# A change to a kernel

A Trainium2 kernel in raw Bass. Each change is traced through the code before it is run; then its result is given, and at the end why.

## The kernel

This version passes the check below. Parts that the changes do not touch are left out, as marked.

~~~python
from contextlib import ExitStack
import concourse.bass as bass
from concourse import mybir
F32 = mybir.dt.float32
F32R = mybir.dt.float32r
ALU = mybir.AluOpType
ACT = mybir.ActivationFunctionType
AX_X = mybir.AxisListType.X
P = 128
BANK = 512
FIRST = 4
EPS = 1e-5
class SbufMap:
    def __init__(self, nc, offset):
        self.nc, self.at = nc, offset
    def tensor(self, name, shape, dtype=F32):
        size = 4
        for n in shape[1:]:
            size *= n
        got = self.nc.alloc_sbuf_tensor_at(name, shape, dtype, offset=self.at)
        self.at += (size + 31) // 32 * 32
        assert self.at <= self.nc.sbuf_usable_end, name
# ... lines 23 to 38 stand in the diff
    JB = L // P
    HALF = JB // 2
    SPLIT = 6
    NAT = JB - SPLIT
    QB = 4
    SB = P // QB
    LAG = 12
    LOW_LAG = 10
    HIGH_LAG = 9
    QUARTER_KEYS = ((0, 1), (1, 2), (2, 4), (4, 6))
    assert L == 2 * BANK and HALF * P == BANK
    place = SbufMap(nc, shared["loaded_at"])
    pb = [place.tensor(f"pb{b}", [P, QB * JB, HALF, SB]) for b in range(2)]
    hi = [[place.tensor(f"pt_hi{b}_{q}", [P, QB, hi_k - lo_k, P], F32R) for q, (lo_k, hi_k) in
           enumerate(QUARTER_KEYS)] for b in range(1)]
    top = SbufMap(nc, shared["top_at"])
    hi.append([(top if q < 3 else place).tensor(f"pt_hi1_{q}", [P, QB, hi_k - lo_k, P], F32R)
               for q, (lo_k, hi_k) in enumerate(QUARTER_KEYS)])
    assert place.at == shared["loaded_end"]
    pt, pt_lo = [], []
    for b in range(4):
        under = SbufMap(nc, place.at)
        pt.append(place.tensor(f"pt{b}", [P, QB, JB, P]))
        pt_lo.append(under.tensor(f"pt_lo{b}", [P, QB, JB, P], F32R))
    assert place.at == shared["first_at"]
    q_hi, q_lo, k_hi, k_lo = ([place.tensor(f"{name}0", [P, L], F32R)] for name in ("q_hi", "q_lo", "k_hi", "k_lo"))
    for name, tiles in (("q_hi", q_hi), ("q_lo", q_lo), ("k_hi", k_hi), ("k_lo", k_lo)):
        tiles.append(place.tensor(f"{name}1", [P, L], F32R))
    assert place.at == shared["nt_at"] + 4 * L * 4
    x_raw = place.tensor("x_raw", [P, L])
    k_raw = place.tensor("k_raw", [P, L])
    q32 = place.tensor("q32", [P, L])
    v_raw = place.tensor("v_raw", [P, SPLIT, P])
    stats = [place.tensor(f"stats{b}", [P, 12]) for b in range(2)]
    mean_var = [place.tensor(f"mean_var{b}", [P, 2]) for b in range(2)]
    var_scaled = [place.tensor(f"var_scaled{b}", [P, 1]) for b in range(2)]
# ... lines 75 to 77 left out
    assert place.at <= shared["nt_at"] + 8 * L * 4
    place = SbufMap(nc, shared["nt_at"] + 8 * L * 4)
# ... lines 80 to 82 left out
    x_half = place.tensor("x_half", [P, BANK])
    probs = [place.tensor(f"probs{b}", [P, L]) for b in range(2)]
    gain_row = place.tensor("gain_row", [P, BANK])
    att_out = [place.tensor(f"att_out{b}", [P, BANK]) for b in range(2)]
# ... lines 87 to 95 left out
    neg_max = place.tensor("neg_max", [P, JB])
    row_sum = [place.tensor(f"row_sum{b}", [P, JB]) for b in range(2)]
    inv_sum = [place.tensor(f"inv_sum{b}", [P, HALF]) for b in range(2)]
    gain = [place.tensor(f"gain{b}", [P, HALF]) for b in range(2)]
    assert place.at <= shared["top_at"]
    ident, minus_half = shared["ident"], shared["minus_half"]
    scores, attended = shared["scores"], shared["attended"]
    first_turned = shared["turned"]
# ... lines 104 to 112 left out
    s_scores, s_max, s_exp, s_blocks = sem("s_scores"), sem("s_max"), sem("s_exp"), sem("s_blocks")
# ... lines 114 to 130 left out
    def quarter_in(h, n, j, parity, lag):
        back = (j - lag) // JB
        at = (j - lag) % JB
        if isinstance(h, int) and h + back < 0 or isinstance(h, int) and h + back >= heads:
            return None
        return n + (j - lag), at // 4, at % 4, h + back, (parity + back) % 2
# ... lines 137 to 148 left out
    def sync(sp):
        def rows_of(h):
            return bass.ts(h, P)
# ... lines 152 to 169 left out
        def send_gain(h, half):
            sp.wait_ge(s_gain, h * 2 + half + 1)
            sp.dma_start(scratch[bass.ds(h * 2 + half, 1), :].rearrange("a (p j) -> (a p) j", p=P),
                          gain[half][:]).then_inc(s_gain_out[half], 16)
        def store_attended(h, b):
            sp.wait_ge(s_att_out, h * 2 + b + 1)
            sp.dma_start(att[rows_of(h), b * BANK:(b + 1) * BANK], att_out[b][:]).then_inc(s_att[b], 16)
        def load_own(t, b):
# ... lines 178 to 181 left out
            sp.dma_start(x_half[:], x[rows_of(t), b * BANK:(b + 1) * BANK]).then_inc(s_res_in, 16)
            sp.wait_ge(s_att[b], t * 16 + 16)
            sp.dma_start(own[:, b * BANK:(b + 1) * BANK], att[rows_of(t), b * BANK:(b + 1) * BANK]
                         ).then_inc(s_own_in, 16)
            sp.wait_ge(s_gain_out[b], 16 * FIRST)
            sp.dma_start(gain_row[:], scratch[bass.ds(t * 2 + b, 1), :].rearrange("a n -> (a n)")
# ... lines 188 to 194 left out
        def load_first(n, tiles):
            sp.wait_ge(s_scores, n)
            sp.wait_ge(s_own_free, 32 * FIRST + 16)
            for k in tiles:
                sp.dma_start(first_n[k][:], in_order[bass.ts(k, P), :]).then_inc(s_f_in[k], 16)
        def slot(h, n, parity, first, last, own_step=None):
            known = isinstance(h, int)
# ... lines 202 to 253 left out
    def gpsimd(pool):
# ... lines 255 to 274 left out
        def add_residual(t, b):
            half = own[:, b * BANK:(b + 1) * BANK]
            pool.wait_ge(s_scaled, t * 2 + (b + 1))
            pool.wait_ge(s_res_in, t * 32 + (b * 16 + 16))
            nc.gpsimd.tensor_tensor(half, half, x_half[:], ALU.add).then_inc(s_added, 1)
# ... lines 280 to 300 left out
        nc.gpsimd.memset(ident[:], 0.0).then_inc(s_const, 1)
        nc.gpsimd.memset(own[:], 0.0).then_inc(s_own_free, 16)
        pool.wait_ge(s_const, 3)
        nc.gpsimd.affine_select(out=ident[:], in_=ident[:], compare_op=ALU.not_equal, fill=1.0, base=0,
# ... lines 305 to 314 left out
    def take_attended(h, n, half, act):
        act.wait_ge(s_pv, n + 4 * half + 4)
        if not (isinstance(h, int) and h == 0):
            act.wait_ge(s_att[half], h * 16)
        nc.scalar.activation(att_out[half][:].rearrange("p (j a c) -> p a j c", j=HALF, c=SB),
                             attended[half][:].rearrange("p (a j c) -> p a j c", j=HALF, c=SB),
                             ACT.Copy).then_inc(s_att_out, 1)
    def scalar(act):
        def rows_of(h):
            return bass.ts(h, P)
        def high_probs(quarter):
# ... lines 326 to 330 left out
            if not (isinstance(head, int) and head < 1):
                act.wait_ge(s_pv, count - (JB - 1))
            nc.scalar.activation(hi[half][q][:], pt[2 * parity + half][:, :, slice(*QUARTER_KEYS[q]), :],
                                 ACT.Copy).then_inc(s_pthi, 1)
# ... lines 335 to 344 left out
        def exps(s, j, b):
            act.wait_ge(s_max, s + 1)
            if not (isinstance(s, int) and s < 2):
                act.wait_ge(s_blocks, s - 1)
            nc.scalar.activation(probs[j % 2][:], scores[j % 2][:], ACT.Exp, bias=neg_max[:, j:j + 1],
                                 accum_out=row_sum[b][:, j:j + 1]).then_inc(s_exp, 1)
        def queries(h, b):
            act.wait_ge(s_qshift, h + 1)
            if not (isinstance(h, int) and h == 0):
# ... lines 354 to 356 left out
        def high_queries(h, n, b):
            act.wait_ge(s_q32, h + 1)
            if not (isinstance(h, int) and h < 2):
                act.wait_ge(s_scores, n - JB)
            nc.scalar.activation(q_hi[b][:], q32[:], ACT.Copy).then_inc(s_qhi, 1)
        def high_keys(h, n, b):
            act.wait_ge(s_k_in, h * 16 + 16)
            if not (isinstance(h, int) and h < 2):
                act.wait_ge(s_scores, n - JB)
            nc.scalar.activation(k_hi[b][:], k_raw[:], ACT.Copy).then_inc(s_khi, 1)
        def high_values(h, n, b):
            act.wait_ge(s_v_in, h * 16 + 16)
            if not (isinstance(h, int) and h < 2):
                act.wait_ge(s_pv, n - JB)
            nc.scalar.activation(v_hi[b][:], v_raw[:, 0:SPLIT, :], ACT.Copy).then_inc(s_vhi, 1)
        def gains(h, half):
            act.wait_ge(s_inv, h * 2 + half + 1)
            if not (isinstance(h, int) and h == 0):
# ... lines 375 to 377 left out
            nc.scalar.activation(gain[half][:], inv_sum[half][:], ACT.Copy, scale=gamma_col[:]).then_inc(s_gain, 1)
# ... lines 379 to 384 left out
        def slot(h, n, parity, first, last, own_step=None):
            known = isinstance(h, int)
# ... lines 387 to 422 left out
        def first_high(u):
            act.wait_ge(s_turn, u + 1)
            nc.scalar.activation(shared["nt_hi"][first_place(u)], first_turned[u % 2], ACT.Copy).then_inc(s_hi, 1)
# ... lines 426 to 440 left out
    def tensor(pe):
        mm = nc.tensor.matmul
        def score_products(s, j, h, b):
            if not (isinstance(s, int) and s < 2):
                pe.wait_ge(s_exp, s - 1)
            queries = slice(j * P, (j + 1) * P)
            for i, (q, k) in enumerate(((q_hi, k_hi), (q_hi, k_lo), (q_lo, k_hi))):
# ... lines 448 to 454 left out
                for c in range(2):
                    last = mm(scores[j % 2][:, c * BANK:(c + 1) * BANK], q[b][:, queries],
                              k[b][:, c * BANK:(c + 1) * BANK], start=(i == 0), stop=(i == 2))
            last.then_inc(s_scores, 1)
        def attended_products(quarter):
# ... lines 460 to 462 left out
            at = 2 * b + half
            if isinstance(h, int) and h == heads - 1 and half == 1:
# ... lines 465 to 470 left out
            if q == 0:
# ... lines 472 to 474 left out
                if not (isinstance(h, int) and h == 0):
                    pe.wait_ge(s_att_out, h * 2 + half - 1)
            first_key, end_key = QUARTER_KEYS[q]
            for key in range(first_key, end_key):
                for i in range(3):
                    v = v_lo if i == 2 else v_hi
                    moved = pt_lo[at][:, :, key, :] if i == 1 else hi[half][q][:, :, key - first_key, :]
                    ins = mm(attended[half][:], v[b][:, key, :], moved, start=(q == 0 and i == 0),
                             stop=(key == SPLIT - 1 and i == 2))
            if q < NAT:
                ins = mm(attended[half][:], v_nat[b][:, q, :], pt[at][:, :, SPLIT + q, :], start=False, stop=False)
            ins.then_inc(s_pv, 1)
        def turn_first(u):
# ... lines 488 to 490 left out
            for i in range(4):
                block = u % 2 * 4 + i
                ins = pe.transpose(first_turned[u % 2][:, i, :], first_n[u // 2][:, block * P:(block + 1) * P],
                                   ident[:])
            ins.then_inc(s_turn, 1)
# ... lines 496 to 509 left out
    def vector(dve):
        def maxima(s, j):
            dve.wait_ge(s_scores, s + 1)
            nc.vector.tensor_reduce(neg_max[:, j:j + 1], scores[j % 2][:], AX_X, ALU.max,
                                    negate=True).then_inc(s_max, 1)
        def blocks(t, j, h):
            half = j // HALF
            dve.wait_ge(s_exp, t + 1)
            if j % HALF == 0 and not (isinstance(h, int) and h == 0):
                dve.wait_ge(s_gather[half], h * GATHERS)
            nc.vector.transpose(pb[half][:, :, j % HALF, :], probs[j % 2][:]).then_inc(s_blocks, 1)
        def statistics(h, b, c):
            if c == 0:
                dve.wait_ge(s_x_in, h * 16 + 16)
            nc.vector.bn_stats(stats[b][:, 6 * c:6 * c + 6],
                               x_raw[:, c * BANK:(c + 1) * BANK]).then_inc(s_stat, 1)
        def variance(h, b):
# ... lines 527 to 529 left out
            nc.vector.tensor_scalar(var_scaled[b][:], mean_var[b][:, 1:2], EPS, float(P),
                                    ALU.add, ALU.mult).then_inc(s_var, 1)
        def inverse_sums(h, half, b):
            if not (isinstance(h, int) and h == 0):
                dve.wait_ge(s_gain, h * 2 + half - 1)
            nc.vector.reciprocal(inv_sum[half][:], row_sum[b][:, half * HALF:(half + 1) * HALF]).then_inc(s_inv, 1)
        def scale_own(t, b):
            dve.wait_ge(s_own_in, t * 32 + (b * 16 + 16))
            dve.wait_ge(s_gain_in, t * 32 + (b * 16 + 16))
            half = own[:, b * BANK:(b + 1) * BANK].rearrange("p (j a c) -> p a j c", j=HALF, c=SB)
            nc.vector.tensor_tensor(half, half, gain_row[:].rearrange("p (a c j) -> p a j c", j=HALF, c=SB),
                                    ALU.mult).then_inc(s_scaled, 1)
        def own_statistics(t, b):
            dve.wait_ge(s_added, t * 2 + (b + 1))
            nc.vector.bn_stats(own_stats[:, 6 * b:6 * b + 6], own[:, b * BANK:(b + 1) * BANK]).then_inc(s_own_stat, 1)
        def own_variance(t):
# ... lines 546 to 548 left out
            nc.vector.tensor_scalar(own_var_eps[:], own_mean_var[:, 1:2], EPS, None, ALU.add).then_inc(s_own_var, 1)
# ... lines 550 to 557 left out
        def low_first(u):
            dve.wait_ge(s_hi, u + 1)
            at = first_place(u)
            nc.vector.tensor_tensor(shared["nt_lo"][at], first_turned[u % 2], as_f32(shared["nt_hi"][at]),
# ... lines 562 to 590 left out
        statistics(0, 0, 0)
        statistics(0, 0, 1)
        dve.wait_ge(s_stat, 2)
        variance(0, 0)
        low_queries(0, 0)
        h, n = over_heads(dve, slot)
        blocks(n - 1, JB - 1, h - 1)
        inverse_sums(h - 1, 1, 1)
        dve.wait_ge(s_vlo, h)
        for u in range(2 * FIRST):
            if u == 6:
                low_probs_end(1)
            if u == 7:
                low_probs_end(3)
            low_first(u)
    return sync, gpsimd, scalar, tensor, vector, scalar_end
def mixture(nc, sem, x, att, x1, scratch, alphas, shared, out):
    rows, D = x1.shape
    tiles = rows // P
    GT = BANK // P
    groups = tiles // GT
    KB = D // P
    E = shared["w2_raw"].shape[2]
    KR = shared["v_hi"].shape[2]
    RB = KR // P
    assert D == 2 * BANK and KR == BANK and RB == 4 and GT == FIRST and KB == 2 * GT
    w1_raw, w1_hi, w1_lo = shared["w1_raw"], shared["w1_hi"], shared["w1_lo"]
    v_raw, v_hi, v_lo = shared["v_raw"], shared["v_hi"], shared["v_lo"]
    u_raw, u_hi, u_lo = shared["u_raw"], shared["u_hi"], shared["u_lo"]
    w2_both = shared["w2_both"]
    w2_raw, b1_col, b2_row = shared["w2_raw"], shared["b1_col"], shared["b2_row"]
    place = SbufMap(nc, shared["end"])
    home = shared["first_n"]
    away = home[2:] + home[:2]
    nt_hi, nt_lo = shared["nt_hi"], shared["nt_lo"]
# ... lines 626 to 636 stand in the diff
    gain_wide = [lent.tensor("gain_wide0", [P, D])]
    x_wide = [lent.tensor("x_wide0", [P, D])]
# ... lines 639 to 645 stand in the diff
    x_wide.append(top_lent.tensor("x_wide1", [P, D]))
    assert top.at == top_lent.at
    ident, minus_half = shared["ident"], shared["minus_half"]
    stats = [place.tensor(f"stats2{b}", [P, 12]) for b in range(2)]
# ... lines 650 to 665 stand in the diff
    s_vuhi, s_vulo = sem("s_vuhi"), sem("s_vulo")
    s_gain_wide = [sem(f"s_gain_wide{b}") for b in range(2)]
    s_mult, s_sum = sem("s_mult"), sem("s_sum")
    s_xin, s_x1 = ([sem(f"{name}{b}") for b in range(2)] for name in ("s_xin", "s_x1"))
    s_x_wide = [sem(f"s_x_wide{b}") for b in range(2)]
    s_stat, s_stats, s_var, s_rstd, s_normed = (sem("s_stat2"), sem("s_stats2"), sem("s_var2"),
                                                sem("s_rstd"), sem("s_normed"))
# ... lines 673 to 683 stand in the diff
    s_v, s_gated = sem("s_v"), sem("s_gated")
    s_y, s_yadd = [sem(f"s_y{b}") for b in range(2)], sem("s_yadd")
    s_res, s_out = ([sem(f"{n}{b}") for b in range(4)] for n in ("s_res", "s_out"))
    def over_groups(eng, slot):
        slot(0, True, False)
        with eng.Fori(1, groups - 1) as g:
            slot(g, False, False)
        slot(groups - 1, False, True)
    LEAD = 2 * GT
    GATHERS = 4 * 16
    def gathered(k):
        return home[k][:].rearrange("p (a k c) -> p a k c", a=4, c=32)
    def tokens_of(nt, k):
        return nt[:, :, k * P:(k + 1) * P].rearrange("p k (a c) -> p a k c", c=32)
    cols = [slice(e * P, (e + 1) * P) for e in range(KB)]
    chunks = [(w1_raw[:, :, c], w1_hi[:, :, c], w1_lo[:, :, c]) for c in cols]
    chunks += [(v_raw[:, k:k + 2, :], v_hi[:, k:k + 2, :], v_lo[:, k:k + 2, :]) for k in range(0, KB, 2)]
    v_ready = len(chunks)
    chunks += [(u_raw[:, k, :], u_hi[:, k, :], u_lo[:, k, :]) for k in range(RB)]
    W1_AT = ((1, 2), (3, 4, 5), (6, 7), (), (), (), (), ())
    VU_AT = ((), (8,), (9,), (10, 11), (), (12, 13), (14, 15), ())
    def weights_loaded(eng, n):
        if n == 0:
            eng.wait_ge(shared["s_w1_low"], 16 * len(shared["w1_low_loads"]))
        if n in shared["w1_high_firsts"]:
            eng.wait_ge(shared["s_w1_high"][shared["w1_high_firsts"].index(n)], 16)
        if n == KB:
            eng.wait_ge(shared["s_v_all"], 16 * len(shared["v_loads"]))
        if n == v_ready:
            eng.wait_ge(s_u_in, 16)
    def sync(sp):
        def load(t, k):
            sp.dma_start(home[k][:], att[bass.ts(t, P), :]).then_inc(s_xin[k % 2], 16)
        def load_gain(t, g, k):
            if k >= 2:
                sp.wait_ge(s_mult, g * GT + (k - 1))
            sp.dma_start(gain_wide[k % 2][:], scratch[bass.ts(t, 2), :].rearrange("a n -> (a n)")
                         .partition_broadcast(P)).then_inc(s_gain_wide[k % 2], 16)
        def load_x(t, g, k):
            if k >= 2:
                sp.wait_ge(s_sum, g * GT + (k - 1))
            sp.dma_start(x_wide[k % 2][:], x[bass.ts(t, P), :]).then_inc(s_x_wide[k % 2], 16)
        def store_x1(t, g, k):
            sp.wait_ge(s_sum, g * GT + (k + 1))
            sp.dma_start(x1[bass.ts(t, P), :], home[k][:]).then_inc(s_x1[k % 2], 16)
        def load_residual(g, i):
            b = i % 4
            if i >= 4:
                sp.wait_ge(s_out[b], g * 32 + (i // 4) * 16)
            elif isinstance(g, int) and g == groups - 1:
                sp.wait_ge(s_out[b], g * 32)
            sp.dma_start(result[b][:], x1[bass.ts(g * GT + i // 2, P), i % 2 * BANK:(i % 2 + 1) * BANK]
                         ).then_inc(s_res[b], 16)
        def store(g, i):
            sp.wait_ge(s_yadd, g * (2 * GT) + (i + 1))
            sp.dma_start(out[bass.ts(g * GT + i // 2, P), i % 2 * BANK:(i % 2 + 1) * BANK],
                         result[i % 4][:]).then_inc(s_out[i % 4], 16)
        def gather(g, k):
            sp.wait_ge(s_squares, g * GT + (k + 1))
            for a in range(4):
                sp.dma_start(gathered(k)[:, a, :, :].rearrange("p k c -> p (k c)"),
# ... lines 745 to 751 stand in the diff
            elif r == 2 and not last:
                sp.wait_ge(s_sum, g * GT + 3)
            for e in range(2):
                sp.dma_start(alpha_wide[r][64 * e:64 * e + 64, :],
                             alphas[bass.ds(g * E + (2 * r + e), 1), :].rearrange("a n -> (a n)")
                             .partition_broadcast(64)).then_inc(s_wide[r], 16)
        def slot(g, first, last):
            if not last:
                t = g * GT + GT
                for k in range(2):
                    if first:
                        sp.wait_ge(s_turn, LEAD)
                    else:
                        sp.wait_ge(s_n_in[k + 2], g * GATHERS)
                    load(t + k, k)
                if first:
                    for s in shared["s_att"]:
                        sp.wait_ge(s, 16 * tiles)
                else:
                    sp.wait_ge(s_y[1], g * GT)
                for k in range(2):
                    if not first and k == 1:
                        for b in range(4):
                            sp.wait_ge(s_out[b], g * 32)
                    load_gain(t + k, g, k)
                    load_x(t + k, g, k)
                if first:
                    sp.dma_start(u_raw[:], shared["u_dram"]).then_inc(s_u_in, 16)
                store_x1(t, g, 0)
                load_x(t + 2, g, 2)
                load_gain(t + 2, g, 2)
                store_x1(t + 1, g, 1)
                load_x(t + 3, g, 3)
                load_gain(t + 3, g, 3)
                gather(g, 0)
# ... lines 787 to 840 left out
                for k in range(GT):
                    low_n(g, k)
        over_groups(pool, slot)
    def high_weights(n, act):
        raw, hi, lo = chunks[n]
        weights_loaded(act, n)
        nc.scalar.activation(hi, raw, ACT.Copy).then_inc(s_whi if n < KB else s_vuhi, 1)
    def scalar_first(act):
        act.wait_ge(shared["s_pre"], 16 * len(shared["loads"]))
        nc.scalar.activation(w2_both[:, :, 0:E], w2_raw[:], ACT.Copy).then_inc(s_w2, 1)
        act.wait_ge(shared["s_pv"], KB * (tiles - 1))
        high_weights(0, act)
    def scalar(act):
        def high_hidden(g, e):
            act.wait_ge(s_hidden, g * KB + (e + 1))
            if isinstance(g, int) and g == 0 and e == 0:
                act.wait_ge(shared["s_att_out"], 2 * tiles)
            if not (isinstance(g, int) and g == 0 and e < 2):
                act.wait_ge(s_route, g * KB + (e - 1))
            nc.scalar.activation(hidden[e % 2][:], work[e % 2], ACT.Relu,
                                 bias=b1_col[:, e:e + 1]).then_inc(s_relu, 1)
            act.wait_ge(s_relu, g * KB + (e + 1))
            nc.scalar.activation(ht_hi[e % 2][:], hidden[e % 2][:], ACT.Copy).then_inc(s_hhi, 1)
        def high_gated(g, r):
            act.wait_ge(s_gated, g * RB + (r + 1))
            nc.scalar.activation(gt_hi[:, r, :], gated[:, r, :], ACT.Copy).then_inc(s_ghi, 1)
        def high_n(g, k):
            if k == 0:
                act.wait_ge(s_v, g * RB + RB)
            act.wait_ge(s_n_in[k], g * GATHERS + GATHERS)
            nc.scalar.activation(tokens_of(nt_hi, k), gathered(k), ACT.Copy).then_inc(s_nhi, 1)
        def slot(g, first, last):
            for e in range(KB):
                if first:
                    for n in W1_AT[e] + VU_AT[e]:
# ... lines 876 to 886 stand in the diff
                for k in range(GT):
                    high_n(g, k)
        over_groups(act, slot)
    def tensor(pe):
        mm = nc.tensor.matmul
        def hidden_products(g, e):
            def product(k, i):
                if k == 0 and i == 0:
                    if e == 0 and isinstance(g, int) and g == 0:
                        pe.wait_ge(s_lo, LEAD)
                    elif e == 0:
                        pe.wait_ge(s_nlo, g * GT)
                    if isinstance(g, int) and g == 0:
                        pe.wait_ge(s_wlo, e + 1)
                    if e >= 2:
                        pe.wait_ge(s_relu, g * KB + (e - 1))
                    elif not (isinstance(g, int) and g == 0):
                        pe.wait_ge(s_gated, g * GT + (e - 1))
                w, n = ((w1_hi, nt_hi[:, k, :]), (w1_lo, nt_hi[:, k, :]), (w1_hi, nt_lo[:, k, :]))[i]
                ins = mm(work[e % 2], w[:, k, cols[e]], n, start=(k == 0 and i == 0),
                         stop=(k == KB - 1 and i == 2))
                if k == KB - 1 and i == 2:
                    ins.then_inc(s_hidden, 1)
            return [lambda k=k, i=i: product(k, i) for k in range(KB) for i in range(3)]
        def router_products(g, e):
            def product(i):
                if i == 0:
                    pe.wait_ge(s_hlo, g * KB + (e + 1))
# ... lines 915 to 937 stand in the diff
                    if isinstance(g, int) and g == 0 and r == 0:
                        pe.wait_ge(s_vulo, v_ready - KB)
                    if r >= 2:
                        pe.wait_ge(s_relu, g * KB + (KB + r - 3))
                w, n = ((v_hi, nt_hi[:, d, :]), (v_lo, nt_hi[:, d, :]), (v_hi, nt_lo[:, d, :]))[i]
                ins = mm(value_ps[r], w[:, d, r * P:(r + 1) * P], n, start=(d == 0 and i == 0),
                         stop=(d == KB - 1 and i == 2))
                if d == KB - 1 and i == 2:
                    ins.then_inc(s_v, 1)
            return [lambda d=d, i=i: product(d, i) for d in range(KB) for i in range(3)]
        def expert_products(g, k):
            def product(c, r, i):
                if k == 0 and c == 0 and i == 0:
                    pe.wait_ge(s_glo, g * RB + (r + 1))
                if r == 0 and i == 0:
                    if c == 0 and k == 0 and isinstance(g, int) and g == 0:
                        pe.wait_ge(s_vulo, len(chunks) - KB)
                    if not (isinstance(g, int) and g == 0 and k == 0):
                        pe.wait_ge(s_yadd, g * (2 * GT) + (2 * k + c - 1))
                w, u = ((gt_hi, u_hi), (gt_hi, u_lo), (gt_lo, u_hi))[i]
                ins = mm(y_ps[c], w[:, r, k * P:(k + 1) * P], u[:, r, c * BANK:(c + 1) * BANK],
                         start=(r == 0 and i == 0), stop=(r == RB - 1 and i == 2))
                if r == RB - 1 and i == 2:
                    ins.then_inc(s_y[c], 1)
            order = [(c, r) for c in range(2) for r in range(RB)]
            if k == 0:
                order = [(c, r) for c in range(2) for r in range(RB - 1)] + [(c, RB - 1) for c in range(2)]
            return [lambda c=c, r=r, i=i: product(c, r, i) for c, r in order for i in range(3)]
        def issue_all(functions):
            for issue in functions:
                issue()
        def slot(g, first, last):
            for e in range(KB):
# ... lines 971 to 985 stand in the diff
                issue_all(expert_products(g, k))
        over_groups(pe, slot)
    def low_weights(n, dve):
        raw, hi, lo = chunks[n]
        dve.wait_ge(s_whi, n + 1)
        nc.vector.tensor_tensor(lo, raw, as_f32(hi), ALU.subtract).then_inc(s_wlo, 1)
    def vector_first(dve):
        dve.wait_ge(s_w2, 1)
        nc.vector.tensor_tensor(w2_both[:, :, E:2 * E], w2_raw[:], as_f32(w2_both[:, :, 0:E]),
                                ALU.subtract).then_inc(s_w2, 1)
        low_weights(0, dve)
    def vector(dve):
        def scale_and_add(g, k):
            dve.wait_ge(s_xin[k % 2], g * 32 + (k // 2 * 16 + 16))
            dve.wait_ge(s_gain_wide[k % 2], g * 32 + (k // 2 * 16 + 16))
            halves = home[k][:].rearrange("p (h j q) -> p h j q", h=2, q=P)
            nc.vector.tensor_tensor(halves, halves, gain_wide[k % 2][:].rearrange("p (h q j) -> p h j q", h=2, q=P),
                                    ALU.mult).then_inc(s_mult, 1)
            dve.wait_ge(s_x_wide[k % 2], g * 32 + (k // 2 * 16 + 16))
            dve.wait_ge(s_mult, g * GT + (k + 1))
            nc.vector.tensor_tensor(home[k][:], home[k][:], x_wide[k % 2][:], ALU.add).then_inc(s_sum, 1)
        def statistics(g, k):
            dve.wait_ge(s_sum, g * GT + (k + 1))
            for c in range(2):
                nc.vector.bn_stats(stats[k % 2][:, 6 * c:6 * c + 6],
                                   home[k][:, c * BANK:(c + 1) * BANK]).then_inc(s_stat, 1)
        def variance(g, k, others=None):
            nc.vector.bn_aggr(mean_var[k][:], stats[k % 2][:]).then_inc(s_stats, 1)
            dve.wait_ge(s_stats, g * GT + (k + 1))
            if others is not None:
                dve.wait_ge(s_stat, others)
            nc.vector.tensor_scalar(var_eps[k][:], mean_var[k][:, 1:2], EPS, None, ALU.add).then_inc(s_var, 1)
        def normalise(g, k):
            dve.wait_ge(s_x1[k % 2], g * 32 + (k // 2 * 16 + 16))
            dve.wait_ge(s_rstd, g * GT + (k + 1))
            nc.vector.tensor_scalar(home[k][:], home[k][:], mean_var[k][:, 0:1], rstd[k][:],
                                    ALU.subtract, ALU.mult).then_inc(s_normed, 1)
        def turn_squares(g, k, first):
            dve.wait_ge(s_normed, g * GT + (k + 1))
            if k >= 2:
                dve.wait_ge(s_nlo, g * GT + (k - 1))
            elif not first:
                dve.wait_ge(s_nlo, g * GT)
            nc.vector.transpose(away[k][:].rearrange("p (m c) -> p m c", c=32), home[k][:]).then_inc(s_squares, 1)
        def low_hidden(g, e):
            dve.wait_ge(s_hhi, g * KB + (e + 1))
            nc.vector.tensor_tensor(ht_lo[e % 2][:], hidden[e % 2][:], as_f32(ht_hi[e % 2][:]),
                                    ALU.subtract).then_inc(s_hlo, 1)
        def low_gated(g, r):
            dve.wait_ge(s_ghi, g * RB + (r + 1))
# ... lines 1036 to 1058 stand in the diff
            nc.vector.tensor_tensor(gated[:, r, :], value_ps[r], alpha_wide[r][:], ALU.mult).then_inc(s_gated, 1)
        def add_residual(g, i):
            dve.wait_ge(s_y[i % 2], g * GT + (i // 2 + 1))
            dve.wait_ge(s_res[i % 4], g * 32 + (i // 4 * 16 + 16))
            nc.vector.tensor_tensor(result[i % 4][:], y_ps[i % 2], result[i % 4][:],
                                    ALU.add).then_inc(s_yadd, 1)
        def measure(g, k):
            statistics(g, k)
            dve.wait_ge(s_stat, g * (2 * GT) + (2 * k + 2))
        def hidden_stage(g, e):
            if e == 2:
                scale_and_add(g, 0)
            if e == 3:
                scale_and_add(g, 1)
                measure(g, 0)
            if e == 4:
                measure(g, 1)
                normalise(g, 0)
                turn_squares(g, 0, False)
            if e == 5:
                normalise(g, 1)
                turn_squares(g, 1, False)
            if e == 7:
                scale_and_add(g, 2)
        def first_hidden_stage(g, e):
            for n in W1_AT[e]:
                low_weights(n, dve)
            if e == 3:
                scale_and_add(g, 0)
            if e == 4:
                scale_and_add(g, 1)
                measure(g, 0)
            if e == 5:
                measure(g, 1)
                normalise(g, 0)
                turn_squares(g, 0, True)
# ... lines 1095 to 1133 left out
def cross_attention_and_mixture(nc, x, ctx, ctx_t, gamma, u_t, v_t, w1, b1_t, w2, b2, out):
    D, KR = v_t.shape
    E = w2.shape[1]
    KB, RB = D // P, KR // P
    att = nc.dram_tensor("attended_rows", tuple(x.shape), F32, kind="Internal").ap()
    x1 = nc.dram_tensor("x1", tuple(x.shape), F32, kind="Internal").ap()
    in_order = nc.dram_tensor("in_order", (BANK, D), F32, kind="Internal").ap()
    alphas = nc.dram_tensor("alphas", (x.shape[0] // BANK * E, BANK), F32, kind="Internal").ap()
    scratch = nc.dram_tensor("gains", (2 * x.shape[0] // P, BANK), F32, kind="Internal").ap()
    place = SbufMap(nc, (nc.sbuf_base + 31) // 32 * 32)
    shared = {
        "w2_raw": place.tensor("w2_raw", [P, KB, E]),
        "w2_both": place.tensor("w2_both", [P, KB, 2 * E], F32R),
        "b1_col": place.tensor("b1_col", [P, KB]),
        "b2_row": place.tensor("b2_row", [P, E]),
        "ident": place.tensor("ident", [P, P]),
# ... lines 1150 to 1152 left out
    def place_raw(name, blocks, width):
        low = SbufMap(nc, place.at)
        shared[name + "_raw"] = place.tensor(name + "_raw", [P, blocks, width])
        shared[name + "_lo"] = low.tensor(name + "_lo", [P, blocks, width], F32R)
    shared["loaded_at"] = place.at
    place_raw("w1", KB, D)
    place_raw("v", KB, KR)
    shared["loaded_end"] = place.at
    shared["w1_hi"] = place.tensor("w1_hi", [P, KB, D], F32R)
    place_raw("u", RB, D)
    shared["v_hi"] = place.tensor("v_hi", [P, KB, KR], F32R)
    shared["first_at"] = place.at
    shared["first_n_at"] = place.at
    shared["first_n"] = [place.tensor(f"first_n{k}", [P, D]) for k in range(FIRST)]
    shared["nt_at"] = place.at
    shared["nt_hi"] = place.tensor("nt_hi", [P, KB, BANK], F32R)
    shared["nt_lo"] = place.tensor("nt_lo", [P, KB, BANK], F32R)
    shared["u_hi"] = place.tensor("u_hi", [P, RB, D], F32R)
    shared["end"] = place.at
    shared["top_at"] = nc.sbuf_usable_end // 32 * 32 - 4 * BANK * 4
    w1_rows, v_rows = (a.rearrange("(k p) n -> p k n", p=P) for a in (w1, v_t))
    shared["loads"] = [(shared["w2_raw"][:], w2.rearrange("(k p) e -> p k e", p=P)),
                       (shared["b1_col"][:], b1_t),
                       (shared["b2_row"][:], b2.partition_broadcast(P))]
    shared["w1_low_loads"] = [(shared["w1_raw"][:, k, :], w1_rows[:, k, :]) for k in range(KB // 2)]
    bounds = (0, P, 3 * P, D)
    shared["w1_high_firsts"] = [lo // P for lo in bounds[:-1]]
    shared["w1_high_loads"] = [(shared["w1_raw"][:, KB // 2:, lo:hi], w1_rows[:, KB // 2:, lo:hi])
                               for lo, hi in zip(bounds, bounds[1:])]
    shared["v_loads"] = [(shared["v_raw"][:, k:k + 2, :], v_rows[:, k:k + 2, :]) for k in range(0, KB, 2)]
    shared["u_dram"] = u_t.rearrange("(k p) d -> p k d", p=P)
    with ExitStack() as stack:
        def sem(name):
            return stack.enter_context(nc.semaphore(name))
        def psum(name, shape):
            return stack.enter_context(nc.psum_tensor(name, shape, F32))
        for name in ("s_pre", "s_const", "s_pv", "s_att_out", "s_turn", "s_hi", "s_lo", "s_w1_low", "s_v_all"):
            shared[name] = sem(name)
        shared["s_att"] = [sem(f"s_att{b}") for b in range(2)]
        shared["s_w1_high"] = [sem(f"s_w1_high{k}") for k in range(len(shared["w1_high_loads"]))]
        scores = shared["scores"] = [psum(f"scores{b}", [P, 2 * BANK]) for b in range(2)]
        spare = [psum(f"spare{b}", [P, 4, P]) for b in range(2)]
        attended = shared["attended"] = [psum(f"attended{b}", [P, BANK]) for b in range(2)]
        halves = [slice(c * BANK, (c + 1) * BANK) for c in range(2)]
        shared["turned"] = [tile[:] for tile in spare]
# ... lines 1198 to 1204 stand in the diff
        block = stack.enter_context(nc.Block())
        @block.sync
        def _(sp):
            attention_parts[0](sp)
            mixture_parts[0](sp)
        @block.gpsimd
        def _(pool):
            attention_parts[1](pool)
            mixture_parts[1](pool)
        @block.scalar
        def _(act):
            attention_parts[2](act)
            scalar_first(act)
            scalar_end(act)
            mixture_parts[2](act)
        @block.tensor
        def _(pe):
            attention_parts[3](pe)
            mixture_parts[3](pe)
        @block.vector
        def _(dve):
            attention_parts[4](dve)
            vector_first(dve)
            mixture_parts[4](dve)
def kernel(**inputs):
    import numpy as np
    import concourse.bacc as bacc
    from concourse.bass_utils import run_bass_kernel_spmd
    x = np.asarray(inputs["x"])
    ctx = np.asarray(inputs["ctx_2048"])
    B, S, D = x.shape
    heads = B * S // P
    U, V = np.asarray(inputs["L0_ffn_U"]), np.asarray(inputs["L0_ffn_V"])
    experts, _, rank = U.shape
    ctx_t = ctx.reshape(heads, P, 2, 2, D // P, P // 4).transpose(0, 5, 3, 2, 4, 1)
# ... lines 1240 to 1261 left out
~~~

## The check

Each version is built for the chip and then run in the instruction-level simulator with its race detector on. The run must end, and the outputs must be finite and agree with the reference within bounds. A version can fail by a data race, a semaphore race, a deadlock, NaN or inf, wrong values, a read of memory that it has not written, or a refusal by the build. The simulator fills memory that was never written with NaN and refuses most reads of bytes that still belong to an earlier tile.

## Change 1, to the kernel above

~~~diff
--- before.py
+++ after.py
@@ -23,16 +23,6 @@
         return got
 def as_f32(tile):
     return tile.bitcast(F32)
-def interleave(big, small, lead, rate):
-    big, small = list(big), list(small)
-    order = big[:lead]
-    del big[:lead]
-    while big or small:
-        order += small[:rate]
-        del small[:rate]
-        order += big[:1]
-        del big[:1]
-    return order
 def attention(nc, sem, x, ctx, ctx_t, gamma, att, x1, in_order, scratch, shared):
     rows, L = x.shape
     heads = rows // P
@@ -626,11 +616,15 @@
     under, low_under = SbufMap(nc, place.at), SbufMap(nc, place.at)
     gated = under.tensor("gated", [P, RB, BANK])
     gt_lo = low_under.tensor("gt_lo", [P, RB, BANK], F32R)
+    SQ = BANK // 32
+    turned = SbufMap(nc, place.at)
+    alpha_t = turned.tensor("alpha_t", [32, BANK])
     ht_hi = [place.tensor(f"ht_hi{b}", [P, BANK], F32R) for b in range(2)]
     low, after = SbufMap(nc, place.at), SbufMap(nc, place.at)
     hidden = [place.tensor(f"hidden{b}", [P, BANK]) for b in range(2)]
     ht_lo = [low.tensor(f"ht_lo{b}", [P, BANK], F32R) for b in range(2)]
-    logits_t = after.tensor("logits_t", [2 * E, BANK])
+    logits_t = after.tensor("logits_t", [32, BANK])
+    logit_squares = after.tensor("logit_squares", [32, SQ, 32])
     assert place.at == under.at
     lent, wide = SbufMap(nc, place.at), SbufMap(nc, place.at + RB // 2 * BANK * 4)
     gt_hi = place.tensor("gt_hi", [P, RB, BANK], F32R)
@@ -639,7 +633,6 @@
     assert place.at == lent.at
     alpha_wide = [place.tensor(f"alpha_wide{r}", [P, BANK]) for r in range(2)]
     alpha_wide += [wide.tensor(f"alpha_wide{r}", [P, BANK]) for r in range(2, RB)]
-    alpha_t = place.tensor("alpha_t", [GT * E, P])
     top, top_lent = SbufMap(nc, shared["top_at"]), SbufMap(nc, shared["top_at"])
     result = [top.tensor(f"result{b}", [P, BANK]) for b in range(4)]
     gain_wide.append(top_lent.tensor("gain_wide1", [P, D]))
@@ -650,16 +643,12 @@
     mean_var = [place.tensor(f"mean_var2{k}", [P, 2]) for k in range(GT)]
     var_eps = [place.tensor(f"var_eps{k}", [P, 1]) for k in range(GT)]
     rstd = [place.tensor(f"rstd{k}", [P, 1]) for k in range(GT)]
-    logit_part = place.tensor("logit_part", [P, GT, E])
-    logits = place.tensor("logits", [P, GT, E])
-    centred = place.tensor("centred", [P, GT, E])
-    neg_max = place.tensor("neg_max2", [P, GT])
-    e_logits = place.tensor("e_logits", [P, GT, E])
-    e_sum = place.tensor("e_sum", [P, GT])
-    inv_sum = place.tensor("inv_sum2", [P, GT])
-    alpha = place.tensor("alpha", [P, GT, E])
+    logits = logit_squares[:, :, 0:E]
+    neg_max = place.tensor("neg_max2", [32, SQ])
+    e_sum = place.tensor("e_sum", [32, SQ])
+    inv_sum = place.tensor("inv_sum2", [32, SQ])
     assert place.at <= shared["top_at"]
-    work, lt_ps, l_ps, y_ps = (shared[name] for name in ("work", "lt_ps", "l_ps", "y_ps"))
+    work, lt_ps, y_ps = (shared[name] for name in ("work", "lt_ps", "y_ps"))
     value_ps = shared["spare"] + work
     s_u_in = sem("s_u_in")
     s_w2, s_whi, s_wlo = sem("s_w2"), sem("s_whi"), sem("s_wlo")
@@ -673,11 +662,11 @@
     s_turn, s_lo = shared["s_turn"], shared["s_lo"]
     s_squares, s_nhi, s_nlo = sem("s_squares"), sem("s_nhi"), sem("s_nlo")
     s_n_in = [sem(f"s_n_in{k}") for k in range(GT)]
-    s_at_turn, s_at, s_at_out = sem("s_at_turn"), sem("s_at"), sem("s_at_out")
+    s_at, s_at_out = sem("s_at"), sem("s_at_out")
     s_wide = [sem(f"s_wide{r}") for r in range(RB)]
     s_ghi, s_glo = sem("s_ghi"), sem("s_glo")
     s_hidden, s_hhi, s_relu, s_hlo = sem("s_hidden"), sem("s_hhi"), sem("s_relu"), sem("s_hlo")
-    s_route, s_lt_out, s_l = sem("s_route"), sem("s_lt_out"), sem("s_l")
+    s_route, s_lt_out, s_lsq = sem("s_route"), sem("s_lt_out"), sem("s_lsq")
     s_lpart, s_logits, s_negmax, s_centred, s_exp, s_esum, s_inv, s_alpha = (
         sem("s_lpart"), sem("s_logits"), sem("s_negmax"), sem("s_centred"), sem("s_exp2"), sem("s_esum"),
         sem("s_inv2"), sem("s_alpha"))
@@ -745,7 +734,7 @@
                              away[k][32 * a:32 * a + 32, :].rearrange("p (g n) -> p g n", g=4)).then_inc(s_n_in[k], 16)
         def store_alpha(g):
             sp.wait_ge(s_at, g + 1)
-            sp.dma_start(alphas[bass.ts(g, E), :].rearrange("e (k p) -> k e p", k=GT), alpha_t[:]).then_inc(s_at_out, 16)
+            sp.dma_start(alphas[bass.ts(g, E), :], alpha_t[0:E, :]).then_inc(s_at_out, 16)
         def spread_alpha(g, r, last):
             if r == 0:
                 sp.wait_ge(s_at_out, g * 16 + 16)
@@ -876,11 +865,9 @@
                         high_weights(n, act)
                 high_hidden(g, e)
             act.wait_ge(s_route, g * KB + KB)
-            nc.scalar.activation(logits_t[:], lt_ps[0:2 * E, :], ACT.Copy).then_inc(s_lt_out, 1)
+            nc.scalar.activation(logits_t[:], lt_ps[0:32, :], ACT.Copy).then_inc(s_lt_out, 1)
             act.wait_ge(s_centred, g + 1)
-            nc.scalar.activation(e_logits[:], centred[:], ACT.Exp).then_inc(s_exp, 1)
-            act.wait_ge(s_at_turn, g + 1)
-            nc.scalar.activation(alpha_t[:], lt_ps[0:GT * E, 0:P], ACT.Copy).then_inc(s_at, 1)
+            nc.scalar.activation(logits, logits, ACT.Exp).then_inc(s_exp, 1)
             for r in range(RB):
                 high_gated(g, r)
             if not last:
@@ -915,23 +902,13 @@
                     if e == 0 and isinstance(g, int) and g == 0:
                         pe.wait_ge(s_w2, 2)
                     elif e == 0:
-                        pe.wait_ge(s_at, g)
+                        pe.wait_ge(s_lt_out, g)
                     mm(lt_ps[0:2 * E, :], w2_both[:, e, :], ht_hi[e % 2][:], start=(e == 0),
                        stop=(e == KB - 1), skip_group_check=True)
                 else:
                     mm(lt_ps[0:E, :], w2_both[:, e, 0:E], ht_lo[e % 2][:], start=False,
                        stop=(e == KB - 1), skip_group_check=True).then_inc(s_route, 1)
             return [lambda i=i: product(i) for i in range(2)]
-        def turn_logits(g):
-            def turn(k):
-                ins = pe.transpose(l_ps[:, k, 0:2 * E], logits_t[:, k * P:(k + 1) * P],
-                                   ident[0:2 * E, 0:2 * E])
-                if k == GT - 1:
-                    ins.then_inc(s_l, 1)
-            return [lambda k=k: turn(k) for k in range(GT)]
-        def turn_alpha(g):
-            pe.wait_ge(s_alpha, g + 1)
-            pe.transpose(lt_ps[0:GT * E, 0:P], alpha[:].rearrange("p k e -> p (k e)"), ident[:]).then_inc(s_at_turn, 1)
         def value_products(g, r):
             def product(d, i):
                 if d == 0 and i == 0:
@@ -971,15 +948,8 @@
                 big = hidden_products(g, e)
                 issue_all(big[:18] + (router_products(g, e - 1) if e else []) + big[18:])
             big = value_products(g, 0)
-            issue_all(big[:12] + router_products(g, KB - 1) + big[12:20])
-            pe.wait_ge(s_lt_out, g + 1)
-            if not (isinstance(g, int) and g == 0):
-                pe.wait_ge(s_logits, g)
-            issue_all(interleave(big[20:], turn_logits(g), 1, 2))
-            big = value_products(g, 1)
-            issue_all(big[:16])
-            turn_alpha(g)
-            issue_all(big[16:])
+            issue_all(big[:12] + router_products(g, KB - 1) + big[12:])
+            issue_all(value_products(g, 1))
             for r in range(2, RB):
                 issue_all(value_products(g, r))
             for k in range(GT):
@@ -1036,23 +1006,27 @@
             nc.vector.tensor_tensor(gt_lo[:, r, :], gated[:, r, :], as_f32(gt_hi[:, r, :]),
                                     ALU.subtract).then_inc(s_glo, 1)
         def softmax(g):
-            dve.wait_ge(s_l, g + 1)
-            nc.vector.tensor_tensor(logit_part[:], l_ps[:, :, 0:E], b2_row[:].unsqueeze(1).to_broadcast([P, GT, E]),
-                                    ALU.add).then_inc(s_lpart, 1)
+            dve.wait_ge(s_lt_out, g + 1)
+            nc.vector.transpose(logit_squares[:].rearrange("p m c -> p (m c)"), logits_t[:]).then_inc(s_lsq, 1)
+            dve.wait_ge(s_lsq, g + 1)
+            nc.vector.tensor_tensor(logits, logit_squares[:, :, 0:E],
+                                    b2_row[0:32, :].unsqueeze(1).to_broadcast([32, SQ, E]), ALU.add).then_inc(s_lpart, 1)
             dve.wait_ge(s_lpart, g + 1)
-            nc.vector.tensor_tensor(logits[:], l_ps[:, :, E:2 * E], logit_part[:], ALU.add).then_inc(s_logits, 1)
+            nc.vector.tensor_tensor(logits, logit_squares[:, :, E:2 * E], logits, ALU.add).then_inc(s_logits, 1)
             dve.wait_ge(s_logits, g + 1)
-            nc.vector.tensor_reduce(neg_max[:], logits[:], AX_X, ALU.max, negate=True).then_inc(s_negmax, 1)
+            nc.vector.tensor_reduce(neg_max[:], logits, AX_X, ALU.max, negate=True).then_inc(s_negmax, 1)
             dve.wait_ge(s_negmax, g + 1)
-            nc.vector.tensor_tensor(centred[:], logits[:], neg_max[:].unsqueeze(2).to_broadcast([P, GT, E]),
+            nc.vector.tensor_tensor(logits, logits, neg_max[:].unsqueeze(2).to_broadcast([32, SQ, E]),
                                     ALU.add).then_inc(s_centred, 1)
             dve.wait_ge(s_exp, g + 1)
-            nc.vector.tensor_reduce(e_sum[:], e_logits[:], AX_X, ALU.add).then_inc(s_esum, 1)
+            nc.vector.tensor_reduce(e_sum[:], logits, AX_X, ALU.add).then_inc(s_esum, 1)
             dve.wait_ge(s_esum, g + 1)
             nc.vector.reciprocal(inv_sum[:], e_sum[:]).then_inc(s_inv, 1)
             dve.wait_ge(s_inv, g + 1)
-            nc.vector.tensor_tensor(alpha[:], e_logits[:], inv_sum[:].unsqueeze(2).to_broadcast([P, GT, E]),
+            nc.vector.tensor_tensor(logits, logits, inv_sum[:].unsqueeze(2).to_broadcast([32, SQ, E]),
                                     ALU.mult).then_inc(s_alpha, 1)
+            dve.wait_ge(s_alpha, g + 1)
+            nc.vector.transpose(alpha_t[:], logit_squares[:].rearrange("p m c -> p (m c)")).then_inc(s_at, 1)
         def gate(g, r):
             dve.wait_ge(s_v, g * RB + (r + 1))
             dve.wait_ge(s_wide[r], g * 32 + 32)
@@ -1198,7 +1172,6 @@
         shared["spare"] = [tile[:].rearrange("p k n -> p (k n)") for tile in spare]
         shared["work"] = [scores[1][:, half] for half in halves]
         shared["lt_ps"] = scores[0][:, halves[0]]
-        shared["l_ps"] = scores[0][:, halves[1]].rearrange("p (i n) -> p i n", n=P)
         shared["y_ps"] = [tile[:] for tile in attended]
         *attention_parts, scalar_end = attention(nc, sem, x, ctx, ctx_t, gamma, att, x1, in_order, scratch, shared)
         *mixture_parts, scalar_first, vector_first = mixture(nc, sem, x, att, x1, scratch, alphas, shared, out)
~~~

### Trace

1. The diff, hunk by hunk.
- `interleave` is removed.
- New `SQ = BANK // 32` = 16. `alpha_t` [32, 512] is placed by `turned` at the start of `ht_hi`. `logits_t` becomes [32, 512], and `logit_squares` [32, 16, 32] follows it in `after`.
- The old `alpha_t` leaves `place`.
- The small softmax tiles go. `logits` becomes the view `logit_squares[:, :, 0:E]`. `neg_max`, `e_sum` and `inv_sum` become [32, 16]. `l_ps` is dropped.
- `s_at_turn` goes, and `s_l` becomes `s_lsq`.
- `store_alpha` reads `alpha_t[0:E, :]`.
- ScalarE copies `lt_ps[0:32, :]` instead of `lt_ps[0:2 * E, :]`, runs Exp in place, and loses the `alpha_t` copy.
- The router's wait at e == 0 moves from `s_at` to `s_lt_out`. `turn_logits` and `turn_alpha` are removed.
- The TensorE slot loses the transposes and the waits on `s_lt_out`, `s_logits` and `s_alpha`.
- `softmax` gains two VectorE transposes and works in place.
- `shared["l_ps"]` is removed.

2. The value of E. It comes from `w2.shape[1]` and is not printed. `spread_alpha` reads row `g * E + (2 * r + e)` for r in 0..3 and e in 0..1, which is rows 0..7 per group, so E = 8 fits. Then 2E = 16 and the old `alpha_t` had GT·E = 32 partitions.

3. Layout. Call `under.at` A, and count 2048 bytes per [·, 512] fp32 row.
- `ht_hi0` is at A, `ht_hi1` at A+2048, `hidden0`/`ht_lo0` at A+4096, `hidden1`/`ht_lo1` at A+6144.
- `gated` and `gt_lo` span A..A+8192, one 2048-byte slice per r.
- `alpha_t` covers A..A+2048, over `ht_hi0` and `gated[:, 0, :]`.
- `logits_t` covers A+4096..A+6144.
- `logit_squares` is 16·32·4 = 2048 bytes at A+6144..A+8192, over `hidden1` and `gated[:, 3, :]`.
- `place.at == under.at` is untouched, and `place` shrinks, so the `top_at` assert holds.

4. Does the widened copy read PSUM that nothing wrote? The router writes only `lt_ps[0:2 * E, :]` and `lt_ps[0:E, :]`, partitions 0..15. The copy now takes partitions 0..31. `lt_ps` is `scores[0][:, halves[0]]`, and `score_products` wrote `scores[j % 2][:, c * BANK:(c + 1) * BANK]` on all 128 partitions during attention, under the same tensor. The Trainium skill, PSUM — Partial Sum Buffer, states that a first matmul clears bits and not data, and that unwritten bytes of the region stay readable with their old values. Partitions 16..31 therefore hold finite attention scores in every group g = 0 to last.

5. Is that read ordered after the attention writes? The copy waits `s_route >= g * KB + KB`, which is 8 for g = 0. The same page states that matmuls start and complete in program order, so the router matmul that raises `s_route` finishes after the score matmuls.

6. Where the stale rows go. The Trainium skill, VectorE: DVE Perf Modes, gives the VectorE transpose as independent 32×32 blocks. So `logit_squares[p, m, c] = logits_t[c, 32m + p]`. Columns 0..7 hold the high part, 8..15 the low part, 16..31 the stale scores. The arithmetic touches only `0:E` and `E:2 * E`. The second transpose gives `alpha_t[c, 32m + p] = logit_squares[p, m, c]`, and the store takes rows 0..7. The result is `alphas[g*8 + e, token]` with token = 32m + p. The old store wrote token = 128k + p, also natural order. The stale data stops in `alpha_t` rows 16..31.

7. Operands.
- Both transposes are SBUF to SBUF, [32, 512] fp32, both dimensions multiples of 32.
- All two-input operations start at partition 0, including `b2_row[0:32, :]`, so no quadrant mismatch arises.
- No VectorE instruction in `softmax` reads PSUM now.
- The first add is in place element by element. The second reads columns 8..15 and 0..7 and writes 0..7, with no partial overlap.

8. Chain inside `softmax`, for g = 0, 1 and last, every count g+1: `s_lt_out` → transpose → `s_lsq` → add → `s_lpart` → add → `s_logits` → max → `s_negmax` → centre → `s_centred` → ScalarE Exp → `s_exp` → sum → `s_esum` → reciprocal → `s_inv` → multiply → `s_alpha` → transpose → `s_at`. Each semaphore has one increment per group, and every read has its wait directly before it. No step waits on TensorE beyond `s_route`, so no cycle forms.

9. Are the overwritten bytes free when `softmax` writes them?
- `logit_squares` lands on `hidden1`/`ht_lo1`. The last reader is the router matmul for e = 7, which itself increments `s_route` to 8g+8. The copy waits for it, and the transpose waits for the copy through `s_lt_out`.
- ScalarE's read of `hidden1` precedes it through `s_hhi` → `s_hlo` → router.
- `alpha_t` lands on `ht_hi0`, last read by the router at e = 6, complete before e = 7 by matmul order.

10. Do the `gated` writes wait for the new tenants to be read?
- `gate(g, 0)` writes A..A+2048, where the store DMA reads `alpha_t`. It waits `s_wide[0] >= 32g + 32`. `spread_alpha` at r == 0 waits `s_at_out >= g * 16 + 16`, the store's full count, before issuing. That closes it: 16 then 32 for g = 0, 32 then 64 for g = 1.
- `gate(g, 2)` and `gate(g, 3)` overwrite `logits_t` and `logit_squares`, last read by the two transposes. `store_alpha` waits `s_at >= g + 1` on the sync sequencer, the spreads need its completion, and each gate waits its own `s_wide[r]`. The call order of the spreads is in the left-out lines.

11. Next group. The Relu into `hidden[e % 2]` waits `s_hidden`, whose matmuls follow the expert products that waited `s_glo` up to 4g+4, so after all gates and both transposes. The `ht_hi0` write follows the same chain and so comes after the store of `alpha_t`.

12. Removed waits.
- The router's `s_at` wait guarded `lt_ps` against the old ScalarE read. The only reader left is the copy, and `pe.wait_ge(s_lt_out, g)` covers it: 1 for g = 1.
- `s_logits` guarded `l_ps`, which is gone.
- `s_lt_out` and `s_alpha` on TensorE served the removed transposes.
- While ScalarE reads the `lt_ps` bank, the value products write `spare` and `work`, which are other banks.
- `turn_alpha` tied later value products to `s_alpha`. `value_ps[2]` and `value_ps[3]` keep `s_relu >= g * KB + (KB + r - 3)`, 7 and 8 for g = 0. `value_ps[0]` and `value_ps[1]` are read by the previous group's gates, which precede the expert products through `s_ghi` and `s_glo`.
- ScalarE's `high_gated` writes `gt_hi` after `s_gated`, unaffected by the lost `s_at_turn` wait.

13. Weighing. No printed line shows an unordered pair, a cycle or a wrong index. The riskiest new access is the copy of `lt_ps[0:32, :]`, closed by the full-partition matmul in `score_products` and by the store reading only `alpha_t[0:E, :]`. Second is `alpha_t` over `gated[:, 0, :]`, closed by `sp.wait_ge(s_at_out, g * 16 + 16)`. The remaining risk lies in the aliased names and in E being inferred. The version is expected to pass.

Verdict before the run: it passes the check (chance of passing: 77 in 100).

### Result

The version passed the check. It also gave the right result on a Trainium2 chip.

## Why change 1 passed

A near version read memory that it had not written, or went out of bounds:

~~~text
RuntimeError: Attempt to read data for sbuf tensor logits_t_151 (id: 108) accessed memory that's potentially conflicting with
  - ht_lo0_149 (line 20, 
~~~

From that version to this one:

~~~diff
--- before.py
+++ after.py
@@ -620,5 +620,4 @@
     turned = SbufMap(nc, place.at)
     alpha_t = turned.tensor("alpha_t", [32, BANK])
-    alpha_squares = turned.tensor("alpha_squares", [32, SQ, 32])
     ht_hi = [place.tensor(f"ht_hi{b}", [P, BANK], F32R) for b in range(2)]
     low, after = SbufMap(nc, place.at), SbufMap(nc, place.at)
@@ -645,5 +644,5 @@
     var_eps = [place.tensor(f"var_eps{k}", [P, 1]) for k in range(GT)]
     rstd = [place.tensor(f"rstd{k}", [P, 1]) for k in range(GT)]
-    logits = place.tensor("logits", [32, SQ, E])
+    logits = logit_squares[:, :, 0:E]
     neg_max = place.tensor("neg_max2", [32, SQ])
     e_sum = place.tensor("e_sum", [32, SQ])
@@ -867,7 +866,7 @@
                 high_hidden(g, e)
             act.wait_ge(s_route, g * KB + KB)
-            nc.scalar.activation(logits_t[0:2 * E, :], lt_ps[0:2 * E, :], ACT.Copy).then_inc(s_lt_out, 1)
+            nc.scalar.activation(logits_t[:], lt_ps[0:32, :], ACT.Copy).then_inc(s_lt_out, 1)
             act.wait_ge(s_centred, g + 1)
-            nc.scalar.activation(logits[:], logits[:], ACT.Exp).then_inc(s_exp, 1)
+            nc.scalar.activation(logits, logits, ACT.Exp).then_inc(s_exp, 1)
             for r in range(RB):
                 high_gated(g, r)
@@ -1011,22 +1010,22 @@
             nc.vector.transpose(logit_squares[:].rearrange("p m c -> p (m c)"), logits_t[:]).then_inc(s_lsq, 1)
             dve.wait_ge(s_lsq, g + 1)
-            nc.vector.tensor_tensor(logits[:], logit_squares[:, :, 0:E],
+            nc.vector.tensor_tensor(logits, logit_squares[:, :, 0:E],
                                     b2_row[0:32, :].unsqueeze(1).to_broadcast([32, SQ, E]), ALU.add).then_inc(s_lpart, 1)
             dve.wait_ge(s_lpart, g + 1)
-            nc.vector.tensor_tensor(logits[:], logit_squares[:, :, E:2 * E], logits[:], ALU.add).then_inc(s_logits, 1)
+            nc.vector.tensor_tensor(logits, logit_squares[:, :, E:2 * E], logits, ALU.add).then_inc(s_logits, 1)
             dve.wait_ge(s_logits, g + 1)
-            nc.vector.tensor_reduce(neg_max[:], logits[:], AX_X, ALU.max, negate=True).then_inc(s_negmax, 1)
+            nc.vector.tensor_reduce(neg_max[:], logits, AX_X, ALU.max, negate=True).then_inc(s_negmax, 1)
             dve.wait_ge(s_negmax, g + 1)
-            nc.vector.tensor_tensor(logits[:], logits[:], neg_max[:].unsqueeze(2).to_broadcast([32, SQ, E]),
+            nc.vector.tensor_tensor(logits, logits, neg_max[:].unsqueeze(2).to_broadcast([32, SQ, E]),
                                     ALU.add).then_inc(s_centred, 1)
             dve.wait_ge(s_exp, g + 1)
-            nc.vector.tensor_reduce(e_sum[:], logits[:], AX_X, ALU.add).then_inc(s_esum, 1)
+            nc.vector.tensor_reduce(e_sum[:], logits, AX_X, ALU.add).then_inc(s_esum, 1)
             dve.wait_ge(s_esum, g + 1)
             nc.vector.reciprocal(inv_sum[:], e_sum[:]).then_inc(s_inv, 1)
             dve.wait_ge(s_inv, g + 1)
-            nc.vector.tensor_tensor(alpha_squares[:, :, 0:E], logits[:], inv_sum[:].unsqueeze(2).to_broadcast([32, SQ, E]),
+            nc.vector.tensor_tensor(logits, logits, inv_sum[:].unsqueeze(2).to_broadcast([32, SQ, E]),
                                     ALU.mult).then_inc(s_alpha, 1)
             dve.wait_ge(s_alpha, g + 1)
-            nc.vector.transpose(alpha_t[:], alpha_squares[:].rearrange("p m c -> p (m c)")).then_inc(s_at, 1)
+            nc.vector.transpose(alpha_t[:], logit_squares[:].rearrange("p m c -> p (m c)")).then_inc(s_at, 1)
         def gate(g, r):
             dve.wait_ge(s_v, g * RB + (r + 1))
~~~

The fragile place is `nc.vector.transpose(logit_squares[:]..., logits_t[:])`. It reads all 32 partitions of `logits_t`, and `after` places that tensor over `hidden0`/`ht_lo0`. The simulator refuses most reads of bytes that still belong to an earlier tile. This rule comes from the check, and the message applies it.

The near version copied only `logits_t[0:2 * E, :]`. Partitions from 2E to 31 were never written under that name, so they still belonged to `ht_lo0`. The message, as far as it is printed, names this pair, `logits_t_151` against `ht_lo0_149`. The printed part does not name the instruction, but the transpose is the only printed instruction that reads `logits_t`.

The line `nc.scalar.activation(logits_t[:], lt_ps[0:32, :], ACT.Copy)` writes all 32 partitions first. Its extra source partitions were written by `score_products` under `scores[0]`. The Trainium skill, PSUM — Partial Sum Buffer, states that a first matmul clears bits and leaves unwritten bytes readable with their old data.

The second transpose has the same shape of risk. The near version wrote only `alpha_squares[:, :, 0:E]` and then read all 32 columns. That read comes later, so its refusal is not run. Here `logits = logit_squares[:, :, 0:E]` keeps the work in a tile that the first transpose wrote in full. The store `alpha_t[0:E, :]` drops the stale rows.

The trace in hindsight. Steps 4 and 6 hold: the widened copy reads written PSUM, and the stale rows never reach `alphas`. 

The trace tested the copy's source but never stated its purpose, which is to write all 32 partitions of `logits_t` under that name before the transpose. The near version's message shows this was the deciding risk.

Step 2 inferred E = 8 from `spread_alpha`. Step 10 rested on the left-out call order of the spreads. Step 12's claim for `value_ps[0]` and `value_ps[1]` leaned on `low_gated` and `gate` calls that are left out. The pass settles the doubts about aliased names and the spread order for this run.

To carry over. When a 32×32 VectorE transpose reads a tensor placed over another tile's bytes, check that every partition and column it reads, padding included, was first written under that tensor's name. Then follow the padding to the line that drops it.
